# A change to a kernel

A Trainium2 kernel in Tile for eight cores. Each change is traced through the code before it is run; then its result is given, and at the end why.

## The inputs

From the reference program:

~~~python
kernel_name = 'mk_hybrid_d1_jaxref_r8_8b4b0c'
~~~

The reference program's inputs, by name, type and shape, before any split over the cores:

~~~text
L0_attn_a_query: bfloat16 [4, 512, 256]
L0_attn_a_key: bfloat16 [2, 256, 256]
L0_attn_a_value: bfloat16 [2, 256, 256]
L0_attn_a_Wqkv: bfloat16 [768, 256]
L0_attn_a_Wproj: bfloat16 [256, 256]
L0_attn_a_bproj: bfloat16 [256]
L0_attn_b_Wq: bfloat16 [256, 2048]
L0_attn_b_Wk: bfloat16 [256, 2048]
L0_attn_b_Wv: bfloat16 [256, 2048]
L0_attn_b_Wb: bfloat16 [256, 16]
L0_attn_b_bb: bfloat16 [16]
L0_attn_b_Wg: bfloat16 [256, 2048]
L0_attn_b_Wo: bfloat16 [2048, 256]
L0_attn_b_qconv_w: bfloat16 [2048, 4]
L0_attn_b_qconv_b: bfloat16 [2048]
L0_attn_b_kconv_w: bfloat16 [2048, 4]
L0_attn_b_kconv_b: bfloat16 [2048]
L0_attn_b_qn_w: bfloat16 [128]
L0_attn_b_qn_b: bfloat16 [128]
L0_attn_b_kn_w: bfloat16 [128]
L0_attn_b_kn_b: bfloat16 [128]
L0_ffn_w1: bfloat16 [256, 256]
L0_ffn_w3: bfloat16 [256, 256]
L0_ffn_w2: bfloat16 [256, 256]
L0_ffn_wr: bfloat16 [8, 256]
~~~

## The kernel

This version passes the check below. Parts that the changes do not touch are left out, as marked.

~~~python
import numpy as np
import ml_dtypes
from concourse import mybir, bass
from concourse.libnrt import PhysicalAddress, get_dma_mask_from_physical, logical_to_physical_core_id
from concourse.kernels.custom_comms.operand import DstId, remote_transfer
BF = mybir.dt.bfloat16
F32 = mybir.dt.float32
ACT = mybir.ActivationFunctionType
ALU = mybir.AluOpType
# ... lines 10 to 15 stand in the diff
        "L0_attn_b_Wk": (None, "hbm"),
        "L0_attn_b_Wv": (None, "hbm"),
        "L0_attn_b_Wg": (None, "hbm"),
        "L0_attn_b_Wo": ("hbm", None),
        "L0_attn_b_Wb": (None, "hbm"),
        "L0_attn_b_bb": ("hbm",),
        "L0_attn_b_qconv_w": ("hbm", None),
        "L0_attn_b_qconv_b": ("hbm",),
# ... lines 24 to 26 left out
def p2p(cc, tc, sem, plan, waits):
    for arm in tc.SwitchCoreId([mybir.EngineType.Pool], n=512):
# ... lines 29 to 34 left out
        else:
            taken = 0
            transfers = []
            for d, src, dst, n_eng in sends:
# ... lines 39 to 41 left out
                assert len(mine) == n_eng
                mask = sum(1 << e for e in mine)
                taken |= mask
                pa = PhysicalAddress.from_phys(pd)
                assert pa.rid == arm.pa.rid
                transfers.append(remote_transfer(
                    dst_ids=[DstId(rid=pa.rid, pnc=pa.pnc)], dma_engine_mask=mask,
                    remote_sem=sem.sem, src=src, dst=dst))
# ... lines 50 to 53 left out
def kernel(tc, ins, outs):
# ... lines 55 to 58 left out
    V, S, G, T = nc.vector, nc.scalar, nc.gpsimd, nc.tensor
# ... lines 60 to 80 left out
    es = contextlib.ExitStack()
    with es:
        cst = es.enter_context(tc.sbuf_pool(name="cst", bufs=1))
        wk = es.enter_context(tc.sbuf_pool(name="wk", bufs=2))
        esa = contextlib.ExitStack()
        pa_ = esa.enter_context(tc.sbuf_pool(name="pa", bufs=1))
# ... lines 87 to 89 left out
        def load_x(b, eng):
            eng.dma_start(out=xall[:, 2 * b:2 * b + 2, :],
                          in_=x[b, bass.ds(half * 256, 256), :].rearrange("(q p) d -> p q d", p=128))
        for a, eng in ((0, nc.scalar), (1, nc.sync)):
            eng.dma_start(out=wraw[:, a, :], in_=wqkv_d[2 * a:2 * a + 2, bass.ds(bq * 48, 48), :])
        for b in range(4):
            load_x(b, nc.scalar if b % 2 == 0 else nc.sync)
        ident = cst.tile([128, 128], BF, name="ident")
        G.memset(ident[:], 1.0)
        G.affine_select(out=ident[:], in_=ident[:], pattern=[[1, 128]], compare_op=ALU.is_equal, fill=0.0, base=0, channel_multiplier=-1)
        def load(name, shape, src, dt=BF, eng=None):
            t = cst.tile(shape, dt, name=name)
# ... lines 102 to 104 left out
        for nm, key in (("wproj", "L0_attn_a_Wproj"), ("w1", "L0_ffn_w1"), ("w3", "L0_ffn_w3"), ("w2", "L0_ffn_w2")):
# ... lines 106 to 116 left out
        xown = load("xown", [128, 2, 256], x.rearrange("b s d -> (b s) d")[bass.ds(pid * 256, 256), :].rearrange("(q p) d -> p q d", p=128))
        bproj = load("bproj", [128, 256], ins["L0_attn_a_bproj"][:].unsqueeze(0).broadcast_to([128, 256]))
        flags = load("flags", [128, 2], c_flag[bass.ds(pid, 1), :].broadcast_to([128, 2]), F32)
# ... lines 120 to 135 left out
        recv = cst.tile([128, 2, 512], BF, name="recv")
        kout = cst.tile([128, 8, 512], BF, name="kout")
        kvo = [pa_.tile([128, 2, 392], BF, name=f"kvo{i}") for i in range(2)]
        kvp = [pa_.tile([128, 2, 392], BF, name=f"kvp{i}") for i in range(2)]
        zeros = cst.tile([128, 272], BF, name="zeros")
        V.memset(zeros[:], 0.0)
        neghalf = cst.tile([128, 16], F32, name="neghalf")
        V.memset(neghalf[:], -0.5)
        epst = cst.tile([128, 1], F32, name="epst")
        V.memset(epst[:], EPS)
        onesb = cst.tile([128, 1], BF, name="onesb")
# ... lines 147 to 155 left out
        def layernorm(src, n, dst, pool, tag):
            P = src(0).shape[0]
            st = pool.tile([P, n, 6], F32, name=tag + "_st")
            mv = pool.tile([P, n, 2], F32, name=tag + "_mv")
            rs = pool.tile([P, n, 1], F32, name=tag + "_rs")
            for i in range(n):
                V.bn_stats(out=st[:, i, :], in_=src(i))
                V.bn_aggr(out=mv[:, i, :], in_=st[:, i, :])
            V.tensor_scalar(out=rs[:], in0=mv[:, :, 1:2], scalar1=EPS, scalar2=None, op0=ALU.add)
            G.tensor_tensor(out=rs[:], in0=rs[:], in1=neghalf[:P, 0:n].unsqueeze(2), op=ALU.pow)
            for i in range(n):
                V.tensor_scalar(out=dst(i), in0=src(i), scalar1=mv[:, i, 0:1], scalar2=rs[:, i, :],
                                op0=ALU.subtract, op1=ALU.mult)
# ... lines 169 to 175 left out
        def kv_tile(b, own, n):
            t = (kvo if own else kvp)[b // 2][:, b % 2, :]
            return t[:, 128 * n:128 * n + 128], t[:, 256 + 68 * n:324 + 68 * n].rearrange("p (j e) -> p j e", e=17)
        for b in range(4):
            for n in range(2):
                G.memset(kv_tile(b, True, n)[1][:, :, 16:17], 1.0)
        ctxn = cst.tile([128, 2, 256], BF, name="ctxn")
        ctxT = cst.tile([128, 2, 256], BF, name="ctxT")
        x1 = cst.tile([128, 2, 256], F32, name="x1")
        QM = {}
        wT = {}
        esq = contextlib.ExitStack()
        psa = esq.enter_context(tc.psum_pool(name="psa", bufs=1))
        def tb(shape, dt=F32):
            return psa.tile(list(shape), dt, name="tb", bufs=2)
        esm = contextlib.ExitStack()
        esm.enter_context(tc.manual_schedule(engines={mybir.EngineType.PE, mybir.EngineType.Activation, mybir.EngineType.DVE, mybir.EngineType.Pool}))
        rden = cst.tile([128, 4, 2, 4, 1], F32, name="rden")
        cpb = [psa.tile([128, 2, 2, 4, 17], F32, name=f"cps{i}") for i in range(2)]
# ... lines 195 to 199 left out
        wsum = wk.tile([96, 2, 1], F32, name="wsum")
        V.reduce_sum(out=wsum[:], in_=wraw[:], axis=AX.X)
        V.tensor_scalar(out=wsum[:], in0=wsum[:], scalar1=1.0 / 256, scalar2=None, op0=ALU.mult)
        wcen = pa_.tile([96, 2, 256], BF, name="wcen")
        for a in range(2):
            V.tensor_scalar(out=wcen[:, a, :], in0=wraw[:, a, :], scalar1=wsum[:, a, :], scalar2=None, op0=ALU.subtract)
        pt = tb((128, 2, 192), BF)
        for a in range(2):
            for k in range(2):
                T.transpose(pt[:, k, 96 * a:96 * a + 96], wcen[:, a, 128 * k:128 * k + 128], ident[:96, :96])
        wqkvT = pa_.tile([128, 2, 192], BF, name="wqkvT")
        for c in range(3):
            V.tensor_copy(out=wqkvT[:, :, 64 * c:64 * c + 64].rearrange("p k (j e) -> p k j e", e=16),
                          in_=pt[:].rearrange("p k (j r) -> p k j r", r=48)[:, :, :, 16 * c:16 * c + 16])
        RS, XP = {}, {}
        def prep_x(b):
            pt = tb((128, 2, 2, 128), BF)
            for i in range(2):
                for k in range(2):
                    T.transpose(pt[:, k, i, :], xall[:, 2 * b + i, 128 * k:128 * k + 128], ident[:])
            XP[b] = pt
        def prep_stats(b):
            st = wk.tile([128, 2, 6], F32, name="lna_st")
            mv = wk.tile([128, 2, 2], F32, name="lna_mv")
            rs = wk.tile([128, 2, 1], F32, name="lna_rs", bufs=4)
            for i in range(2):
                V.bn_stats(out=st[:, i, :], in_=xall[:, 2 * b + i, :])
            for i in range(2):
                V.bn_aggr(out=mv[:, i, :], in_=st[:, i, :])
            V.tensor_scalar(out=rs[:], in0=mv[:, :, 1:2], scalar1=EPS, scalar2=None, op0=ALU.add)
            G.tensor_tensor(out=rs[:], in0=rs[:], in1=neghalf[:, 0:2].unsqueeze(2), op=ALU.pow)
            RS[b] = rs
        def prep_xg(b):
            xg = wk.tile([128, 2, 256], BF, name="xg")
            V.tensor_copy(out=xg[:], in_=XP[b][:].rearrange("p k i t -> p k (i t)"))
            XP[b] = xg
        def prep_qkv(b):
            xg, qk = XP[b], qkt[b % 2]
            pk = tb((128, 2, 192))
# ... lines 239 to 241 left out
            r4 = RS[b][:].unsqueeze(3).broadcast_to([128, 2, 4, 16])
            def src(c):
                return pk[:, :, 64 * c:64 * c + 64].rearrange("p i (j e) -> p i j e", e=16)
            for c in range(2):
                V.tensor_tensor(out=qk[:, 2 * c:2 * c + 2, :].rearrange("p i (j f) -> p i j f", f=32)[:, :, :, 0:16],
                                in0=src(c), in1=r4, op=ALU.mult)
            for i in range(2):
                V.tensor_tensor(out=kv_tile(b, True, i)[1][:, :, 0:16], in0=src(2)[:, i], in1=r4[:, i], op=ALU.mult)
        def prep_t(b):
            pt = tb((128, 4, 128), BF)
            for i in range(4):
                T.transpose(pt[:, i, :], qkt[b % 2][:, i, :], ident[:])
            V.tensor_copy(out=kvo[b // 2][:, b % 2, 0:256], in_=pt[:, 2:4, :].rearrange("p i t -> p (i t)"))
            qs = wk.tile([128, 256], BF, name="qsa")
            V.tensor_copy(out=qs[:], in_=pt[:, 0:2, :].rearrange("p i t -> p (i t)"))
            QM[b] = pa_.tile([128, 4, 256], BF, name=f"QM{b}")
            for j in range(4):
                V.tensor_scalar(out=QM[b][:, j, :], in0=qs[:], scalar1=hmask[:, j:j + 1], scalar2=None, op0=ALU.mult)
        CPS = [cpb[b // 2][:, b % 2] for b in range(4)]
        PE = {}
        units = [(b, own, n) for own in (True, False) for b in range(4) for n in range(2)]
        def u_scores(u):
            b, own, n = units[u]
            ps = psa.tile([128, 4, 256], F32, name="sps", bufs=2)
            for jp in range(2):
                T.matmul(ps[:, 2 * jp:2 * jp + 2, :], kv_tile(b, own, n)[0], QM[b][:, 2 * jp:2 * jp + 2, :], start=True, stop=True)
            pe = wk.tile([128, 4, 256], BF, name="pexp", bufs=3)
            S.activation(out=pe[:], in_=ps[:], func=ACT.Exp, scale=0.25)
            PE[u] = pe
        def u_values(u):
            b, own, n = units[u]
            for j in range(4):
                for q in range(2):
                    T.matmul(CPS[b][:, q, j, :], PE[u][:, j, 128 * q:128 * q + 128], kv_tile(b, own, n)[1][:, j, :],
                             start=False, stop=(not own and n == 1), skip_group_check=True)
        def normalise(b, cps):
# ... lines 278 to 283 stand in the diff
                T.transpose(pt[:, q, :], ctxn[:, q, 128 * k:128 * k + 128], ident[:])
            V.tensor_copy(out=ctxT[:, k, :], in_=pt[:].rearrange("p q t -> p (q t)"))
        def small_weight(nm, alloc, copy):
            pt = alloc((128, 2, 256), BF)
            for k in range(2):
                for o in range(2):
                    T.transpose(pt[:, k, 128 * o:128 * o + 128], wsmall[nm][:, o, 128 * k:128 * k + 128], ident[:])
            wT[nm] = cst.tile([128, 2, 256], BF, name=nm + "T")
            copy(out=wT[nm][:], in_=pt[:])
        def router_weight(alloc, copy):
            pt = alloc((128, 2, 8), BF)
            for k in range(2):
                T.transpose(pt[:, k, :], wr_raw[:, 128 * k:128 * k + 128], ident[:8, :8])
            copy(out=wrT[:], in_=pt[:])
# ... lines 298 to 301 left out
        diag = cst.tile([128, 2, 8, 4, 128], BF, name="diag")
        def constants_b():
            nvf = cst.tile([128, 4], F32, name="nvf")
            G.tensor_copy(out=nvf[:], in_=nv[:])
            vec = cst.tile([128, 4], F32, name="vec")
            G.tensor_tensor(out=vec[:, 0:1], in0=nvf[:, 0:1], in1=nvf[:, 2:3], op=ALU.mult)
            G.tensor_tensor(out=vec[:, 1:2], in0=nvf[:, 2:3], in1=nvf[:, 1:2], op=ALU.mult)
            G.tensor_tensor(out=vec[:, 2:3], in0=nvf[:, 0:1], in1=nvf[:, 3:4], op=ALU.mult)
            pw = cst.tile([128, 128], F32, name="pw")
            G.tensor_scalar(out=pw[:], in0=projm, scalar1=vec[:, 0:1], scalar2=None, op0=ALU.mult)
            gvb = cst.tile([128, 128], F32, name="gvb")
            G.tensor_copy(out=gvb[:], in_=vec[:, 1:2].broadcast_to([128, 128]))
            bqb = cst.tile([128, 128], F32, name="bqb")
            G.tensor_copy(out=bqb[:], in_=nvf[:, 1:2].broadcast_to([128, 128]))
            def m(pcm, i):
                if i == 0:
                    T.matmul(pcm[:, 0:128], projm, pw[:], start=True, stop=True)
                elif i == 1:
                    T.matmul(pcm[:, 128:256], gvb[:], projm, start=True, stop=True)
                else:
                    T.matmul(pcm[:, 256:257], projm, vec[:, 2:3], start=True, stop=True)
                    T.matmul(pcm[:, 257:258], bqb[:], nvf[:, 3:4], start=True, stop=True)
            return nvf, m
        def constants_c(nvf, pcm):
            cms = cst.tile([128, 258], F32, name="cms")
            S.copy(out=cms[:], in_=pcm[:, 0:258])
            cadd = cst.tile([128, 2], F32, name="cadd")
            G.tensor_scalar(out=cadd[:], in0=cms[:, 256:258], scalar1=1.0 / 128, scalar2=None, op0=ALU.mult)
            G.tensor_scalar(out=cmat[:], in0=cms[:, 0:128], scalar1=cadd[:, 0:1], scalar2=None, op0=ALU.add)
            for h in range(4):
# ... lines 332 to 341 stand in the diff
                lambda r: [(r ^ 1, kvo[i][:].rearrange("p b c -> p (b c)"), kvp[i][:].rearrange("p b c -> p (b c)"), 8)],
                lambda r: None)
        for b in range(2):
            prep_x(b)
            prep_stats(b)
            prep_xg(b)
        clear(4)
# ... lines 349 to 355 left out
        for b in range(4):
# ... lines 357 to 369 left out
            if b == 2:
                cc.wait_inc(s_k0, 8, acquire=[kvp[0][:]])
                send_kv(1, s_k1)
                cwf = cst.tile([128, 2, 8, 4], F32, name="cwf")
                G.tensor_copy(out=cwf[:], in_=cw[:])
                G.tensor_copy(out=cbf[:], in_=cb[:])
                cc.wait_inc(s_k1, 8, acquire=[kvp[1][:]])
                nvf, cmm = constants_b()
            if b < 3:
                u_values(2 * b + 1)
        for u in range(7, 16):
            if u + 1 < 16:
                u_scores(u + 1)
# ... lines 383 to 399 stand in the diff
        qx = pb.tile([128, 8, 512], BF, name="qs")
        gx = pb.tile([128, 8, 512], BF, name="gs")
        vx = pb.tile([128, 4, 1024], BF, name="vs")
        ya = [pb.tile([128, 4, 128], BF, name=f"ya{g}") for g in range(2)]
# ... lines 404 to 448 stand in the diff
            dl = wk.tile([128, 2, 1], F32, name="dl")
# ... lines 450 to 484 stand in the diff
            return py
        def xmov(k):
            return xT[:, :, k, :]
        def gate(h):
            pg = bank()
# ... lines 490 to 501 stand in the diff
        def stage_p(c):
            h, i = tiles[c]
# ... lines 504 to 512 stand in the diff
                       (r ^ 1, xflat, xT[:, r % 2, :, :].rearrange("p k t -> p (k t)"), 8)],
# ... lines 514 to 551 stand in the diff
                T.matmul(pgf[:, h, :], bw["Wg"][:, k, 128 * h:128 * h + 128], xfix[:, k, :], start=k == 0, stop=k == 1)
        S.activation(out=gx[:, :, 0:8], in_=pgf[:], func=ACT.Silu)
        pz = bank((128, 4, 8))
        for n in range(4):
            for k in range(2):
                T.matmul(pz[:, n, :], xT[:, n // 2, k, 128 * (n % 2):128 * (n % 2) + 128], wb[:, k, :], start=k == 0, stop=k == 1)
# ... lines 558 to 568 stand in the diff
            sqs[c] = sq
        def stage_s(c):
            h, i = tiles[c]
            for j, t in ((0, dsts[i][:, h, :]), (1, sqs[c][:])):
                for n in range(4):
                    T.matmul(stat[:, n, h, i, j:j + 1], t[:, 128 * n:128 * n + 128], onesb[:], start=True, stop=True)
        mean = pb.tile([128, 4, 8, 2], F32, name="mean")
        var = pb.tile([128, 4, 8, 2], F32, name="var")
        sgm = pb.tile([128, 4, 8, 2], F32, name="sgm")
        lnv = pb.tile([128, 4, 8, 2], F32, name="lnv")
        def variance(g):
            s = slice(4 * g, 4 * g + 4)
            V.tensor_scalar(out=mean[:, :, s], in0=stat[:, :, s, :, 0], scalar1=1.0 / 128, scalar2=None, op0=ALU.mult)
            m2 = wk.tile([128, 4, 4, 2], F32, name="m2")
            V.tensor_tensor(out=m2[:], in0=mean[:, :, s], in1=mean[:, :, s], op=ALU.mult)
            V.scalar_tensor_tensor(out=var[:, :, s], in0=stat[:, :, s, :, 1], scalar=1.0 / 128, in1=m2[:], op0=ALU.mult, op1=ALU.subtract)
            V.tensor_scalar(out=var[:, :, s], in0=var[:, :, s], scalar1=0.0, scalar2=EPS, op0=ALU.max, op1=ALU.add)
        def sigma(g):
            s = slice(4 * g, 4 * g + 4)
            G.tensor_tensor(out=sgm[:, :, s], in0=var[:, :, s], in1=half32[:].rearrange("p (n h i) -> p n h i", n=4, h=4), op=ALU.pow)
        def rows_a(g):
            s = slice(4 * g, 4 * g + 4)
            V.tensor_tensor(out=ya[g][:, :, 0:4], in0=sgm[:, :, s, 1], in1=mean[:, :, s, 1], op=ALU.subtract)
            V.tensor_copy(out=ya[g][:, :, 4:8], in_=sgm[:, :, s, 0])
        def rows_b(g):
            s = slice(4 * g, 4 * g + 4)
            rowt = wk.tile([128, 4, 4], F32, name="rowt")
            V.scalar_tensor_tensor(out=rowt[:], in0=lnv[:, :, s, 0], scalar=-0.5, in1=cum[:, :, s], op0=ALU.mult, op1=ALU.subtract)
            V.tensor_copy(out=yb[g][:, :, 0:4], in_=rowt[:])
            V.scalar_tensor_tensor(out=xcol[:, :, s], in0=lnv[:, :, s, 1], scalar=-0.5, in1=xcol[:, :, s], op0=ALU.mult, op1=ALU.add)
            r1 = wk.tile([128, 4, 4], F32, name="r1")
            V.tensor_tensor(out=r1[:], in0=rowt[:], in1=yb[g][:, :, 0:4], op=ALU.subtract)
            V.tensor_copy(out=yb[g][:, :, 4:8], in_=r1[:])
            V.tensor_tensor(out=yb[g][:, :, 8:12], in0=r1[:], in1=yb[g][:, :, 4:8], op=ALU.subtract)
        def rows_t(y, r):
            pt = bank((128, 512), BF)
            for n in range(4):
                T.transpose(pt[:, 128 * n:128 * n + 128], y[:, n, :], ident[:])
            V.tensor_copy(out=r[:], in_=pt[:])
        def recenter(h):
            pk = bank()
            T.matmul(pk[:], selk[:, h % 4, :], ra[h // 4][:], start=True, stop=True)
            V.tensor_tensor(out=kx[:, h, :], in0=pk[:], in1=kx[:, h, :], op=ALU.add)
        z = pb.tile([128, 4, 8], F32, name="z")
        sp = pb.tile([128, 4, 8], F32, name="sp")
# ... lines 614 to 620 stand in the diff
            T.matmul(pc[:, 4:7, :], onesf[:], sp[:, 0:3, :], start=True, stop=True)
            V.tensor_copy(out=cum[:], in_=pc[:, 0:4, :])
            for m in range(3):
                V.tensor_tensor(out=cum[:, m + 1:4, :], in0=cum[:, m + 1:4, :],
                                in1=pc[:, 4 + m:5 + m, :].broadcast_to([128, 3 - m, 8]), op=ALU.add)
# ... lines 626 to 666 stand in the diff
        def decay(h):
            pr = bank()
            T.matmul(pr[:], selrow[:, h % 4, :], rb[h // 4][:], start=True, stop=True)
            dt = wk.tile([128, 1280], BF, name="dt", bufs=3)
            for i in range(4):
                S.activation(out=dt[:, OFF[i]:OFF[i] + 512 - 128 * i], in_=pr[:, 128 * i:512], func=ACT.Exp, bias=xcol[:, i, h:h + 1])
            for base in (0, 896):
                step = 512 if base == 0 else 128
                dv = dt[:, base:base + 2 * step].rearrange("p (b c) -> p b c", b=2)[:, :, 0:128]
                G.affine_select(out=dv, in_=dv, pattern=[[0, 2], [1, 128]], compare_op=ALU.is_ge, fill=0.0, base=0, channel_multiplier=-1)
            dts[h] = dt
        def query(h):
            pq = bank()
            T.matmul(pq[:], cmat[:], qx[:, h, :], start=True, stop=False)
            T.matmul(pq[:], gm[:, h % 4, :], ra[h // 4][:], start=False, stop=True)
            qt = wk.tile([128, 512], BF, name="qt")
            S.copy(out=qt[:], in_=pq[:])
            qts[h] = qt
        def scores(h):
            pas = [bank(), bank(), bank((128, 256))]
# ... lines 687 to 690 left out
            mt = wk.tile([128, 1280], BF, name="mt")
            for b, (lo, hi) in enumerate(SEG):
                V.tensor_tensor(out=mt[:, lo:hi], in0=pas[b][:], in1=dts[h][:, lo:hi], op=ALU.mult)
            mts[h] = mt
        def values(h):
            po = bank()
            for i in range(4):
                T.matmul(po[:, 128 * i:512], vx[:, i, 128 * h:128 * h + 128], mts[h][:, OFF[i]:OFF[i] + 512 - 128 * i],
                         start=i == 0, stop=i == 3, skip_group_check=True)
# ... lines 700 to 711 stand in the diff
                T.matmul(pso[n // 2][:, n % 2, :], ogs[h][:, 128 * n:128 * n + 128], wo[:, h, :],
                         start=h == 0 and n % 2 == 0, stop=h == 7, skip_group_check=True)
        for h in range(8):
            scores(h)
            if h + 1 < 8:
                query(h + 1)
            if h == 0:
# ... lines 719 to 730 stand in the diff
        S.activation(out=dummy[:], in_=ogs[7][0:1, 0:1], func=ACT.Silu)
        project(7)
        attb = pb.tile([128, 2, 512], BF, name="attb")
        V.tensor_copy(out=attb[:, 0, :], in_=pso[0][:].rearrange("p q o -> p (q o)"))
        S.copy(out=attb[:, 1, :], in_=pso[1][:].rearrange("p q o -> p (q o)"))
        p2p(cc, tc, s_rc,
            lambda r: [(r, attb[:, r % 2, :], recv[:, r % 2, :], 8),
# ... lines 738 to 749 stand in the diff
        kv = kout[:].rearrange("p r (q d) -> p r q d", q=2)
        nc.sync.dma_start(out=ov[8:128, 0, 0, :], in_=kv[8:128, 0, 0, :])
        nc.scalar.dma_start(out=ov[:, 0, 1, :], in_=kv[:, 0, 1, :])
        nc.sync.dma_start(out=ov[:, 1:8, :, :], in_=kv[:, 1:8, :, :])
        part2 = ffn(xnT2)
        cc.remote_dma_broadcast_einops(pall2[:], part2[:].rearrange("p o e -> p (o e)"), remote_sem=s_p2, repeat="R p f -> S p R f")
        cc.wait_inc(s_p2, 16, acquire=[pall2[:]])
        py = ffn_rows(pall2)
        orow = wk.tile([8, 256], BF, name="orow")
        V.tensor_tensor(out=orow[:], in0=py[:], in1=x3[0:8, 0, :], op=ALU.add)
        nc.sync.dma_start(out=out[0, 0:8, :], in_=orow[:])
~~~

## The check

Each version is built for the chip and then run in the instruction-level simulator with its race detector on. The run must end, and the outputs must be finite and agree with the reference within bounds. A version can fail by a data race, a semaphore race, a deadlock, NaN or inf, wrong values, a read of memory that it has not written, or a refusal by the build. The simulator fills memory that was never written with NaN and refuses most reads of bytes that still belong to an earlier tile. Tile gives a tile its slot at its first write; tiles of one tag take their slots in the order in which the code first writes them, while other ready work may be reordered; a deadlock over slots is found when the kernel is built. The race detector takes semaphore waits and drains, with what follows from them, as order. Queue order serves between TensorE's matmuls and transposes, except in the row-tile case below; on another engine it does not order a compute instruction's write after an earlier compute instruction's read, whatever the distance. It also counts as data races, when nothing orders them, two engines on one PSUM bank and 32-partition quadrant, reads included; two matmuls from different row tiles of one tiling mode into one bank and quadrant; and two Pool instructions in which different Q7 cores both read or both write the same 16 partitions, the cores being counted from each operand's start partition. A wait on an engine's compute instruction covers its earlier compute instructions. Most reads of SBUF or PSUM bytes last written under another tensor's name are refused, padding included.

## Change 1, to the kernel above

~~~diff
--- before.py
+++ after.py
@@ -10,6 +10,7 @@
 AX = mybir.AxisListType
 GROUPS = [list(range(8))]
 EPS = 1e-5
+SAFE = 1e25
 def input_shard_spec():
     return {
         "L0_attn_b_Wq": (None, "hbm"),
@@ -278,6 +279,9 @@
             V.reciprocal(out=rden[:, b], in_=cps[:, :, :, 16:17])
             V.tensor_tensor(out=ctxn[:, :, 64 * b:64 * b + 64].rearrange("p q (j e) -> p q j e", e=16), in0=cps[:, :, :, 0:16],
                             in1=rden[:, b].broadcast_to([128, 2, 4, 16]), op=ALU.mult)
+        chk = cst.tile([128, 4, 2, 4, 1], F32, name="chk")
+        def check(b, cps):
+            V.tensor_tensor(out=chk[:, b], in0=cps[:, :, :, 16:17], in1=rden[:, b], op=ALU.max)
         def ctx_t(k, alloc):
             pt = alloc((128, 2, 128), BF)
             for q in range(2):
@@ -332,10 +336,12 @@
                 G.tensor_scalar(out=gm[:, h, :], in0=cms[:, 128:256], scalar1=cadd[:, 1:2], scalar2=msk[:, h:h + 1],
                                 op0=ALU.add, op1=ALU.mult)
         tiles = [(h, i) for h in range(8) for i in (1, 0)]
-        def diagonals(c):
-            h, i = tiles[c]
-            for t in range(4):
+        todo = [(c, t) for c in range(16) for t in range(4)]
+        def diagonals(n):
+            for c, t in todo[:n]:
+                h, i = tiles[c]
                 V.tensor_scalar(out=diag[:, i, h, t, :], in0=ident[:], scalar1=cwf[:, i, h, t:t + 1], scalar2=None, op0=ALU.mult)
+            del todo[:n]
         xpb = cst.tile([128, 2, 256], F32, name="xpb")
         def send_kv(i, sem):
             p2p(cc, tc, sem,
@@ -383,17 +389,97 @@
             u_values(u)
             if u >= 9 and u % 2 == 1:
                 normalise((u - 8) // 2, CPS[(u - 8) // 2])
+                check((u - 8) // 2, CPS[(u - 8) // 2])
             if u == 8:
                 small_weight("wproj", tb, V.tensor_copy)
             if u == 9:
                 V.tensor_tensor(out=xpb[:], in0=xown[:], in1=bproj[:].unsqueeze(1).broadcast_to([128, 2, 256]), op=ALU.add)
             if u == 13:
                 ctx_t(0, tb)
-            if 9 <= u < 15:
-                diagonals(u - 9)
+            if u in (9, 10, 11):
+                small_weight(("w1", "w3", "w2")[u - 9], tb, V.tensor_copy)
+            if u == 12:
+                router_weight(tb, V.tensor_copy)
+            if 12 <= u < 15:
+                diagonals(4)
+        cmax = cst.tile([128, 1], F32, name="cmax")
+        V.reduce_max(out=cmax[:], in_=chk[:].rearrange("p b q j o -> p (b q j o)"), axis=AX.X)
+        bad = cst.tile([128, 1], BF, name="bad")
+        V.tensor_scalar(out=bad[:], in0=cmax[:], scalar1=SAFE, scalar2=None, op0=ALU.is_gt)
         ctx_t(1, tb)
+        pbad = tb((1, 1))
+        T.matmul(pbad[:], bad[:], onesb[:], start=True, stop=True)
+        nbad = cst.tile([1, 1], mybir.dt.int32, name="nbad")
+        S.copy(out=nbad[:], in_=pbad[:])
         esq.close()
         esm.close()
+        psb = es.enter_context(tc.psum_pool(name="psb", bufs=1))
+        def bank(shape=(128, 512), dt=F32):
+            return psb.tile(list(shape), dt, name="bk", bufs=8)
+        es.enter_context(tc.manual_schedule(engines={mybir.EngineType.PE, mybir.EngineType.Activation, mybir.EngineType.DVE}))
+        x1q = [x1[:, q, :] for q in range(2)]
+        def project_a(q):
+            po = bank((128, 256))
+            for k in range(2):
+                T.matmul(po[:], ctxT[:, k, 128 * q:128 * q + 128], wT["wproj"][:, k, :], start=k == 0, stop=k == 1)
+            V.tensor_tensor(out=x1[:, q, :], in0=po[:], in1=xpb[:, q, :], op=ALU.add)
+        def ln_t(xt, dst, make):
+            xnb = [wk.tile([128, 256], BF, name=f"ffx{q}") for q in range(2)]
+            st = [wk.tile([128, 6], F32, name=f"ln_st{q}") for q in range(2)]
+            mv = [wk.tile([128, 2], F32, name=f"ln_mv{q}") for q in range(2)]
+            rs = [wk.tile([128, 1], F32, name=f"ln_rs{q}") for q in range(2)]
+            def power(q):
+                V.tensor_scalar(out=rs[q][:], in0=mv[q][:, 1:2], scalar1=EPS, scalar2=None, op0=ALU.add)
+                G.tensor_tensor(out=rs[q][:], in0=rs[q][:], in1=neghalf[:, 0:1], op=ALU.pow)
+            make(0)
+            V.bn_stats(out=st[0][:], in_=xt[:, 0, :])
+            make(1)
+            V.bn_aggr(out=mv[0][:], in_=st[0][:])
+            power(0)
+            V.bn_stats(out=st[1][:], in_=xt[:, 1, :])
+            V.bn_aggr(out=mv[1][:], in_=st[1][:])
+            power(1)
+            for q in range(2):
+                V.tensor_scalar(out=xnb[q][:], in0=xt[:, q, :], scalar1=mv[q][:, 0:1], scalar2=rs[q][:],
+                                op0=ALU.subtract, op1=ALU.mult)
+            for q in range(2):
+                pt = bank((128, 2, 128), BF)
+                for k in range(2):
+                    T.transpose(pt[:, k, :], xnb[q][:, 128 * k:128 * k + 128], ident[:])
+                V.tensor_copy(out=dst[:, :, 128 * q:128 * q + 128], in_=pt[:])
+        xnT1 = cst.tile([128, 2, 256], BF, name="xnT1")
+        ln_t(x1, xnT1, project_a)
+        unsafe = nc.values_load(nbad[0:1, 0:1], min_val=0, max_val=128)
+        with tc.If(unsafe > 0):
+            cflat = ctxn[:].rearrange("p q c -> p (q c)")
+            with tc.For_i(0, 8, 1) as i:
+                for b in range(4):
+                    ps = bank()
+                    for own in (True, False):
+                        t = (kvo if own else kvp)[b // 2][:, b % 2, 0:256]
+                        T.matmul(ps[:, 0 if own else 256:256 if own else 512],
+                                 QM[b][:].rearrange("p j t -> p (j t)")[:, bass.ds(i * 128, 128)], t, start=True, stop=True)
+                    neg = wk.tile([128, 1], F32, name="gneg")
+                    V.reduce_max(out=neg[:], in_=ps[:], axis=AX.X)
+                    V.tensor_scalar(out=neg[:], in0=neg[:], scalar1=-0.25, scalar2=None, op0=ALU.mult)
+                    pr = wk.tile([128, 4, 128], BF, name="gprob")
+                    S.activation(out=pr[:].rearrange("p n k -> p (n k)"), in_=ps[:], func=ACT.Exp, scale=0.25, bias=neg[:])
+                    pt = bank((128, 4, 128), BF)
+                    for n in range(4):
+                        T.transpose(pt[:, n, :], pr[:, n, :], ident[:])
+                    prT = wk.tile([128, 4, 128], BF, name="gprobT")
+                    V.tensor_copy(out=prT[:], in_=pt[:])
+                    pc = bank((128, 17))
+                    for n in range(4):
+                        kv = (kvo if n < 2 else kvp)[b // 2][:, b % 2, :]
+                        T.matmul(pc[:], prT[:, n, :], kv[:, bass.ds((i // 2) * 17 + (256 + 68 * (n % 2)), 17)], start=n == 0, stop=n == 3)
+                    rd = wk.tile([128, 1], F32, name="grd")
+                    V.reciprocal(out=rd[:], in_=pc[:, 16:17])
+                    V.tensor_scalar(out=cflat[:, bass.ds((i % 2) * 256 + (i // 2) * 16 + 64 * b, 16)], in0=pc[:, 0:16],
+                                    scalar1=rd[:], scalar2=None, op0=ALU.mult)
+            for k in range(2):
+                ctx_t(k, bank)
+            ln_t(x1, xnT1, project_a)
         esa.close()
         pb = es.enter_context(tc.sbuf_pool(name="pb", bufs=1, reuse_waits="tile"))
         kx = pb.tile([128, 8, 512], BF, name="ks")
@@ -404,45 +490,28 @@
         yb = [pb.tile([128, 4, 128], BF, name=f"yb{g}") for g in range(2)]
         ra = [pb.tile([128, 512], BF, name=f"ra{g}") for g in range(2)]
         rb = [pb.tile([128, 512], BF, name=f"rb{g}") for g in range(2)]
-        pre = [pb.tile([128, 516], BF, name=f"pre{i}") for i in range(4)]
+        AHEAD = 6
+        pre = [pb.tile([128, 516], BF, name=f"pre{i}") for i in range(AHEAD + 2)]
         for t in ya + yb:
             G.memset(t[:], 0.0)
         for t in pre:
             G.memset(t[:, 0:4], 0.0)
-        psb = es.enter_context(tc.psum_pool(name="psb", bufs=1))
-        def bank(shape=(128, 512), dt=F32):
-            return psb.tile(list(shape), dt, name="bk", bufs=8)
-        es.enter_context(tc.manual_schedule(engines={mybir.EngineType.PE, mybir.EngineType.Activation, mybir.EngineType.DVE}))
         dummy = cst.tile([1, 1], F32, name="dummy")
-        S.activation(out=dummy[:], in_=rden[0:1, 3, 1, 3, :], func=ACT.Silu)
-        for q in range(2):
-            po = bank((128, 256))
-            for k in range(2):
-                T.matmul(po[:], ctxT[:, k, 128 * q:128 * q + 128], wT["wproj"][:, k, :], start=k == 0, stop=k == 1)
-            V.tensor_tensor(out=x1[:, q, :], in0=po[:], in1=xpb[:, q, :], op=ALU.add)
-        small_weight("w1", bank, S.copy)
-        small_weight("w3", bank, S.copy)
-        router_weight(bank, S.copy)
-        small_weight("w2", bank, S.copy)
-        def ln_t(xt, dst, tag):
-            xnb = wk.tile([128, 2, 256], BF, name="ffx")
-            layernorm(lambda i: xt[:, i, :], 2, lambda i: xnb[:, i, :], wk, tag)
-            pt = bank((128, 2, 256), BF)
+        S.activation(out=dummy[:], in_=epst[0:1, :], func=ACT.Silu)
+        def ffn(xnT, fill=(lambda: None,) * 3):
+            ph = [bank((128, 2, 128)) for q in range(2)]
+            pl = bank((128, 2, 8))
+            h1 = [wk.tile([128, 2, 128], BF, name=f"h1{q}") for q in range(2)]
+            h2 = [wk.tile([128, 256], BF, name=f"h2{q}") for q in range(2)]
             for q in range(2):
-                for k in range(2):
-                    T.transpose(pt[:, k, 128 * q:128 * q + 128], xnb[:, q, 128 * k:128 * k + 128], ident[:])
-            V.tensor_copy(out=dst[:], in_=pt[:])
-        def ffn(xnT, mid=lambda: None):
-            ph = bank((128, 2, 256))
-            for o in range(2):
-                for k in range(2):
-                    T.matmul(ph[:, o, :], wT["w1"][:, k, 128 * o:128 * o + 128], xnT[:, k, :], start=k == 0, stop=k == 1)
-            pl = bank((128, 2, 8))
-            for q in range(2):
+                for o in range(2):
+                    for k in range(2):
+                        T.matmul(ph[q][:, o, :], wT["w1"][:, k, 128 * o:128 * o + 128], xnT[:, k, 128 * q:128 * q + 128],
+                                 start=k == 0, stop=k == 1)
                 for k in range(2):
                     T.matmul(pl[:, q, :], xnT[:, k, 128 * q:128 * q + 128], wrT[:, k, :], start=k == 0, stop=k == 1)
-            h1 = wk.tile([128, 2, 256], BF, name="h1")
-            S.activation(out=h1[:], in_=ph[:], func=ACT.Silu)
+                S.activation(out=h1[q][:], in_=ph[q][:], func=ACT.Silu)
+            fill[0]()
             m8 = wk.tile([128, 2, 8], F32, name="m8")
             for q in range(2):
                 V.max(out=m8[:, q, :], in_=pl[:, q, :])
@@ -450,35 +519,33 @@
             V.tensor_tensor(out=dl[:], in0=m8[:, :, 0:1], in1=m8[:, :, 1:2], op=ALU.subtract)
             th = wk.tile([128, 2, 1], F32, name="th")
             S.activation(out=th[:], in_=dl[:], func=ACT.Tanh, scale=0.5)
-            g12 = wk.tile([128, 2, 2], F32, name="g12")
-            V.tensor_scalar(out=g12[:, :, 0:1], in0=th[:], scalar1=0.5, scalar2=0.5, op0=ALU.mult, op1=ALU.add)
-            V.tensor_scalar(out=g12[:, :, 1:2], in0=th[:], scalar1=-0.5, scalar2=0.5, op0=ALU.mult, op1=ALU.add)
-            gk = wk.tile([128, 2, 2, 8], BF, name="gk")
+            eq = wk.tile([128, 2, 2, 8], F32, name="eq")
+            for k in range(2):
+                V.tensor_tensor(out=eq[:, k], in0=pl[:], in1=m8[:, :, k:k + 1].broadcast_to([128, 2, 8]), op=ALU.is_equal)
+            es_ = wk.tile([128, 2, 8], F32, name="eqs")
+            V.tensor_tensor(out=es_[:], in0=eq[:, 0], in1=eq[:, 1], op=ALU.add)
+            ed = wk.tile([128, 2, 8], F32, name="eqd")
+            V.tensor_tensor(out=ed[:], in0=eq[:, 0], in1=eq[:, 1], op=ALU.subtract)
+            V.tensor_tensor(out=ed[:], in0=ed[:], in1=th[:].broadcast_to([128, 2, 8]), op=ALU.mult)
+            gt = wk.tile([128, 2, 8], BF, name="gt")
+            V.tensor_tensor(out=gt[:], in0=ed[:], in1=es_[:], op=ALU.add)
             for q in range(2):
+                ph2 = bank((128, 256))
                 for k in range(2):
-                    V.tensor_scalar(out=gk[:, k, q, :], in0=pl[:, q, :], scalar1=m8[:, q, k:k + 1], scalar2=g12[:, q, k:k + 1],
-                                    op0=ALU.is_equal, op1=ALU.mult)
-            gt = wk.tile([128, 2, 8], BF, name="gt")
-            V.tensor_tensor(out=gt[:], in0=gk[:, 0], in1=gk[:, 1], op=ALU.add)
-            h2 = wk.tile([128, 2, 256], BF, name="h2")
-            ph2 = bank((128, 2, 256))
-            for q in range(2):
-                for k in range(2):
-                    T.matmul(ph2[:, q, :], h1[:, k, 128 * q:128 * q + 128], wT["w3"][:, k, :], start=k == 0, stop=k == 1)
-            S.activation(out=h2[:], in_=ph2[:], func=ACT.Silu)
-            mid()
+                    T.matmul(ph2[:], h1[q][:, k, :], wT["w3"][:, k, :], start=k == 0, stop=k == 1)
+                S.activation(out=h2[q][:], in_=ph2[:], func=ACT.Silu)
+            fill[1]()
             part = wk.tile([128, 2, 8], F32, name="fpart")
             pp = bank((128, 2, 8))
             for o in range(2):
                 for q in range(2):
-                    T.matmul(pp[:, o, :], h2[:, q, 128 * o:128 * o + 128], gt[:, q, :], start=q == 0, stop=q == 1)
-            V.tensor_copy(out=part[:], in_=pp[:])
+                    T.matmul(pp[:, o, :], h2[q][:, 128 * o:128 * o + 128], gt[:, q, :], start=q == 0, stop=q == 1)
+            fill[2]()
+            V.tensor_scalar(out=part[:], in0=pp[:], scalar1=0.5, scalar2=None, op0=ALU.mult)
             return part
         def ffn_rows(pall):
-            tot = wk.tile([128, 16], F32, name="tot")
-            V.reduce_sum(out=tot[:], in_=pall[:].rearrange("p r c -> p c r"), axis=AX.X)
             totb = wk.tile([128, 2, 8], BF, name="totb")
-            V.tensor_copy(out=totb[:], in_=tot[:].rearrange("p (o e) -> p o e", o=2))
+            V.reduce_sum(out=totb[:].rearrange("p o e -> p (o e)"), in_=pall[:].rearrange("p r c -> p c r"), axis=AX.X)
             py = bank((8, 256))
             for k in range(2):
                 T.matmul(py[:], totb[:, k, :], wT["w2"][:, k, :], start=k == 0, stop=k == 1)
@@ -490,12 +557,12 @@
             for k in range(2):
                 T.matmul(pg[:], bw["Wg"][:, k, 128 * h:128 * h + 128], xmov(k), start=k == 0, stop=k == 1)
             S.activation(out=gx[:, h, :], in_=pg[:], func=ACT.Silu)
-        def vproj(n, c):
+        def vproj(n, c, copy):
             pv = bank()
             for k in range(2):
                 T.matmul(pv[:], xT[:, n // 2, k, 128 * (n % 2):128 * (n % 2) + 128],
                          bw["Wv"][:, k, 512 * c:512 * c + 512], start=k == 0, stop=k == 1)
-            V.tensor_copy(out=vx[:, n, 512 * c:512 * c + 512], in_=pv[:])
+            copy(out=vx[:, n, 512 * c:512 * c + 512], in_=pv[:])
         dsts = {1: kx, 0: qx}
         wnm = {1: "Wk", 0: "Wq"}
         sqs = {}
@@ -504,9 +571,7 @@
             pp = bank()
             for k in range(2):
                 T.matmul(pp[:], bw[wnm[i]][:, k, 128 * h:128 * h + 128], xmov(k), start=k == 0, stop=k == 1)
-            V.tensor_copy(out=pre[c % 4][:, 4:516], in_=pp[:])
-        xnT1 = cst.tile([128, 2, 256], BF, name="xnT1")
-        ln_t(x1, xnT1, "lnf")
+            (V.tensor_copy if c % 2 else S.copy)(out=pre[c % (AHEAD + 2)][:, 4:516], in_=pp[:])
         xflat = xnT1[:].rearrange("p k t -> p (k t)")
         p2p(cc, tc, s_xt,
             lambda r: [(r, xflat, xT[:, r % 2, :, :].rearrange("p k t -> p (k t)"), 8),
@@ -514,38 +579,63 @@
             lambda r: None)
         cc.remote_dma_broadcast_einops(xrows[:], x1[0:8, 0, :], remote_sem=s_xr, repeat="R p f -> S p R f")
         cc.wait_inc(s_xt, 16, acquire=[xT[:]])
-        part1 = ffn(xnT1, lambda: [gate(h) for h in range(2)])
+        def fill_a():
+            diagonals(2)
+        def fill_b():
+            for h in range(2):
+                gate(h)
+            diagonals(4)
+        def fill_c():
+            for h in range(2, 5):
+                gate(h)
+        part1 = ffn(xnT1, (fill_a, fill_b, fill_c))
         cc.remote_dma_broadcast_einops(pall1[:], part1[:].rearrange("p o e -> p (o e)"), remote_sem=s_p1, repeat="R p f -> S p R f")
         cc.wait_inc(s_xr, 16, acquire=[xrows[:]])
         cc.wait_inc(s_p1, 16, acquire=[pall1[:]])
-        for h in range(2, 5):
-            gate(h)
+        diagonals(6)
+        stage_p(0)
         py = ffn_rows(pall1)
         x2r = wk.tile([8, 1, 256], F32, name="x2r")
         V.tensor_tensor(out=x2r[:, 0, :], in0=py[:], in1=xrows[:, 0, :], op=ALU.add)
-        xr = wk.tile([8, 1, 256], BF, name="xr")
-        layernorm(lambda i: x2r[:, i, :], 1, lambda i: xr[:, i, :], wk, "lnr")
+        yfl = wk.tile([8, 256], F32, name="yfl")
+        xr = wk.tile([8, 256], BF, name="xr")
+        str_ = wk.tile([8, 6], F32, name="lnr_st")
+        mvr = wk.tile([8, 2], F32, name="lnr_mv")
+        rsr = wk.tile([8, 1], F32, name="lnr_rs")
+        V.bn_stats(out=str_[:], in_=x2r[:, 0, :])
+        V.bn_aggr(out=mvr[:], in_=str_[:])
+        V.tensor_scalar(out=rsr[:], in0=mvr[:, 1:2], scalar1=EPS, scalar2=None, op0=ALU.add)
+        G.tensor_tensor(out=rsr[:], in0=rsr[:], in1=neghalf[:8, 0:1], op=ALU.pow)
+        diagonals(3)
+        V.tensor_scalar(out=xr[:], in0=x2r[:, 0, :], scalar1=mvr[:, 0:1], scalar2=rsr[:], op0=ALU.subtract, op1=ALU.mult)
         for h in range(5, 8):
             gate(h)
-        for c in range(2):
+        for c in range(1, 3):
             stage_p(c)
         pt = bank((128, 2, 8), BF)
         for k in range(2):
-            T.transpose(pt[:, k, :], xr[:, 0, 128 * k:128 * k + 128], ident[:8, :8])
+            T.transpose(pt[:, k, :], xr[:, 128 * k:128 * k + 128], ident[:8, :8])
         dlt = wk.tile([128, 2, 8], F32, name="dlt")
         V.tensor_tensor(out=dlt[:], in0=pt[:], in1=xT[:, 0, :, 0:8], op=ALU.subtract)
         xfix = wk.tile([128, 2, 8], BF, name="xfix")
         for k in range(2):
             V.scalar_tensor_tensor(out=xfix[:, k, :], in0=dlt[:, k, :], scalar=flags[:, 1:2], in1=xT[:, 0, k, 0:8],
                                    op0=ALU.mult, op1=ALU.add)
+        for c in range(3, AHEAD):
+            stage_p(c)
         V.tensor_copy(out=xT[:, 0, :, 0:8], in_=xfix[:])
-        pfx = bank((128, 2, 8))
-        for c in range(2):
+        pfx = bank((128, AHEAD, 8))
+        for c in range(AHEAD):
             h, i = tiles[c]
             for k in range(2):
                 T.matmul(pfx[:, c, :], bw[wnm[i]][:, k, 128 * h:128 * h + 128], xfix[:, k, :], start=k == 0, stop=k == 1)
-        for c in range(2):
+        for c in range(AHEAD):
             V.tensor_copy(out=pre[c][:, 4:12], in_=pfx[:, c, :])
+        V.tensor_scalar(out=yfl[:], in0=py[:], scalar1=flags[0:8, 0:1], scalar2=None, op0=ALU.mult)
+        V.tensor_tensor(out=x1[0:8, 0, :], in0=x1[0:8, 0, :], in1=yfl[:], op=ALU.add)
+        for n in (1, 2):
+            for c in range(2):
+                vproj(n, c, S.copy if c else V.tensor_copy)
         pgf = bank((128, 8, 8))
         for h in range(8):
             for k in range(2):
@@ -558,11 +648,11 @@
         stat = psb.tile([128, 4, 8, 2, 2], F32, name="bk", bufs=8)
         def stage_c(c):
             h, i = tiles[c]
-            if c + 6 < 16:
-                diagonals(c + 6)
+            diagonals(3)
+            assert not todo or todo[0][0] > c
             pc = bank()
             for t in range(4):
-                T.matmul(pc[:], diag[:, i, h, t, :], pre[c % 4][:, 1 + t:513 + t], start=t == 0, stop=t == 3)
+                T.matmul(pc[:], diag[:, i, h, t, :], pre[c % (AHEAD + 2)][:, 1 + t:513 + t], start=t == 0, stop=t == 3)
             S.activation(out=dsts[i][:, h, :], in_=pc[:], func=ACT.Silu, bias=cbf[:, i, h:h + 1])
             sq = wk.tile([128, 512], BF, name="sq", bufs=4)
             V.tensor_tensor(out=sq[:], in0=dsts[i][:, h, :], in1=dsts[i][:, h, :], op=ALU.mult)
@@ -614,7 +704,6 @@
         cum = pb.tile([128, 4, 8], F32, name="cum")
         xcol = pb.tile([128, 4, 8], F32, name="xcol")
         V.tensor_tensor(out=z[:], in0=pz[:], in1=bbr[:].unsqueeze(1).broadcast_to([128, 4, 8]), op=ALU.add)
-        S.activation(out=sp[:], in_=z[:], func=ACT.Softplus)
         def cumulate():
             pc = bank((128, 7, 8))
             T.matmul(pc[:, 0:4, :], tri, sp[:], start=True, stop=True)
@@ -626,41 +715,41 @@
             V.tensor_tensor(out=xcol[:], in0=cum[:], in1=z[:], op=ALU.add)
             V.tensor_tensor(out=xcol[:], in0=xcol[:], in1=sp[:], op=ALU.subtract)
         for c in range(18):
-            if c + 2 < 16:
-                stage_p(c + 2)
             if c < 16:
                 stage_c(c)
+            if c + AHEAD < 16:
+                stage_p(c + AHEAD)
             if c >= 2:
                 stage_s(c - 2)
-            if c == 3:
+            if c == 2:
+                S.activation(out=sp[:], in_=z[:], func=ACT.Softplus)
+            if c == 4:
                 cumulate()
                 pcm = bank((128, 260))
-            if 4 <= c < 7:
-                cmm(pcm, c - 4)
-            if c == 7:
+            if 5 <= c < 8:
+                cmm(pcm, c - 5)
+            if c == 8:
                 constants_c(nvf, pcm)
-            if c == 4:
-                yfl = wk.tile([8, 256], F32, name="yfl")
-                V.tensor_scalar(out=yfl[:], in0=py[:], scalar1=flags[0:8, 0:1], scalar2=None, op0=ALU.mult)
-                V.tensor_tensor(out=x1[0:8, 0, :], in0=x1[0:8, 0, :], in1=yfl[:], op=ALU.add)
             if c == 9:
                 variance(0)
                 sigma(0)
-            if c == 13:
+            if c in (10, 11):
+                vproj(3, c - 10, S.copy)
+            if c in (12, 13):
+                vproj(0, c - 12, S.copy)
+            if c == 14:
                 rows_a(0)
-            if c == 14:
                 rows_t(ya[0], ra[0])
             if c == 15:
-                S.activation(out=lnv[:, :, 0:4], in_=var[:, :, 0:4], func=ACT.Ln)
-                rows_b(0)
-            if c >= 14:
-                vproj(c - 14, 0)
+                S.preload_act_table_set("natural_log_exp_and_others")
+                recenter(0)
+            if c == 16:
+                recenter(1)
         variance(1)
-        S.activation(out=lnv[:, :, 4:8], in_=var[:, :, 4:8], func=ACT.Ln)
-        rows_t(yb[0], rb[0])
-        recenter(0)
-        vproj(0, 1)
-        vproj(1, 1)
+        S.activation(out=lnv[:], in_=var[:], func=ACT.Ln)
+        S.activation(out=sgm[:, :, 4:8], in_=lnv[:, :, 4:8], func=ACT.Exp, scale=0.5)
+        recenter(2)
+        recenter(3)
         OFF = (0, 512, 1024, 896)
         SEG = ((0, 512), (512, 1024), (1024, 1280))
         dts, qts, mts, ogs = {}, {}, {}, {}
@@ -700,12 +789,11 @@
             og = wk.tile([128, 512], BF, name="og")
             V.tensor_tensor(out=og[:], in0=po[:], in1=gx[:, h, :], op=ALU.mult)
             ogs[h] = og
+        rows_b(0)
+        rows_t(yb[0], rb[0])
         query(0)
         decay(0)
-        vproj(2, 1)
-        vproj(3, 1)
         decay(1)
-        recenter(1)
         pso = [psb.tile([128, 2, 256], F32, name="bk", bufs=8) for i in range(2)]
         def project(h):
             for n in range(4):
@@ -719,12 +807,12 @@
                 rows_b(1)
                 rows_t(yb[1], rb[1])
             if h == 1:
-                S.activation(out=sgm[:, :, 4:8], in_=lnv[:, :, 4:8], func=ACT.Exp, scale=0.5)
                 rows_a(1)
                 rows_t(ya[1], ra[1])
             if h + 2 < 8:
                 decay(h + 2)
-                recenter(h + 2)
+                if h + 2 >= 4:
+                    recenter(h + 2)
             if h >= 1:
                 project(h - 1)
             values(h)
@@ -738,12 +826,14 @@
                        (r ^ 1, attb[:, 1 - r % 2, :], recv[:, r % 2, :], 8)],
             lambda r: (16, [recv[:]]))
         x3 = cst.tile([128, 2, 256], F32, name="x3")
-        V.tensor_tensor(out=x3[:].rearrange("p q o -> p (q o)"), in0=recv[:, 0, :], in1=recv[:, 1, :], op=ALU.add)
-        V.tensor_tensor(out=x3[:], in0=x3[:], in1=x1[:], op=ALU.add)
         x3b = cst.tile([128, 512], BF, name="x3b")
-        S.copy(out=x3b[:], in_=x3[:].rearrange("p q o -> p (q o)"))
+        def make_x3(q):
+            s = slice(256 * q, 256 * q + 256)
+            V.tensor_tensor(out=x3[:, q, :], in0=recv[:, 0, s], in1=recv[:, 1, s], op=ALU.add)
+            V.tensor_tensor(out=x3[:, q, :], in0=x3[:, q, :], in1=x1[:, q, :], op=ALU.add)
+            S.copy(out=x3b[:, s], in_=x3[:, q, :])
         xnT2 = cst.tile([128, 2, 256], BF, name="xnT2")
-        ln_t(x3, xnT2, "lnf")
+        ln_t(x3, xnT2, make_x3)
         cc.remote_dma_broadcast_einops(kout[:], x3b[:], remote_sem=s_out, repeat="R p f -> S p R f")
         cc.wait_inc(s_out, 16, acquire=[kout[:]])
         ov = out.rearrange("b (h q p) d -> p (b h) q d", q=2, p=128)
~~~

### Trace

**Step 1. Inventory, in diff order.**
- `SAFE`, `chk` [128,4,2,4,1] and `check`, which reads cps (PSUM) and `rden`.
- `diagonals(n)` now pops from `todo` (64 pairs) instead of taking a tile index.
- u loop: w1, w3, w2 and router transposes move to tag `tb`; 12 diagonals are built there.
- `cmax`, `bad`, `pbad` (tag `tb`), `nbad` int32; pool `psb` opens earlier.
- `project_a` and `ln_t` with per-q tiles; `tc.If` holding a `For_i` with `gneg`, `gprob`, `gprobT`, `grd`.
- `pre` grows from 4 to 8 tiles; `ffn` is split by q with three fills; `ffn_rows` reduces straight into bf16 `totb`.
- `vproj` takes a copy engine; `stage_p` runs 6 ahead; `yfl` and the `x1` update move up.
- Main loop: Softplus, cumulate, cmm, vproj, recenter and Ln move; the tail uses `make_x3`.

**Step 2. Is all of `chk` written before `reduce_max`?** `check` runs at odd u≥9: u=9,11,13,15 give b=0,1,2,3, so all four slices are written. Each follows `normalise`, which writes `rden[:, b]`. Operands are [128,2,4,1], one in PSUM and one in SBUF, which is within VectorE's limit of one PSUM tensor input. Then `bad` [128,1] against `onesb` [128,1] gives [1,1]. ScalarE copies it from PSUM to SBUF as int32, a count from 0 to 128 that matches `max_val=128`. An overflowed denominator gives inf > 1e25, which sets the flag. Nothing is unwritten.

**Step 3. `diagonals`: does each convolution find its diag?** The pops are 4×3=12 (u=12..14), `fill_a` 2, `fill_b` 4, then 6, then 3: 27 in all. `stage_c(c)` pops 3 more first, giving 30+3c. At c=0 the head of `todo` is entry 30, tile 7>0. At c=6 it is entry 48, tile 12>6. At c=11, 63 are done and the head is tile 15>11. At c=12 the list is empty. The assert holds on every trip, and four taps per tile exist before use. `cwf` is written at b==2, before any of it.

**Step 4. `pre` ring.** `stage_p(0..5)` fills slots 0..5. Trip c reads pre[c%8], then `stage_p(c+6)` writes pre[(c+6)%8], last read by tile c-2. At c=0 slot 6 is fresh; at c=2 slot 0 was read by tile 0; at c=9 tile 15 goes to slot 7, read by tile 7. The columns 0:4 of all eight are zeroed by `for t in pre`. The first six tiles used unfixed xT, and `pre[c][:, 4:12]` is patched for c<6 from `pfx` [128,6,8]. Tiles 6..15 are projected after xT is fixed. Values stay right.

**Step 5. vx coverage.** n=1,2 with both c follow the fix; c=10,11 do n=3; c=12,13 do n=0. All eight blocks are written before `values(0)`, and n=0 reads the fixed columns.

**Step 6. Does `py` holding a bank jam tag `bk`?** After `py` is first written come 3 gates, stage_p(1,2), pt, stage_p(3..5) and pfx, 10 tiles, before `yfl` reads it. If slots went strictly round, the eighth would wait for a read queued behind it. Slots come from a free pool, however, and the old code held `py` to c==4, past more tiles than that, and built. Live tiles here are `py` plus a few short ones, under 8. In `ffn`, `ph` takes two, `pl` one, then `ph2`, `pp` and gates, each evacuated in turn. In the main loop `stat`, `pcm` and transient banks stay under 8.

**Step 7. `ffn` values.** Old gates were 0.5±0.5·th. New `gt` = (eq0−eq1)·th + (eq0+eq1), twice the old sum, and `part` is scaled by 0.5. These are equal. Groups in `pl`, `ph[q]` and `pp` open and complete one after another, so a later start flag clears bits of finished sums only; the Trainium skill's PSUM page says the clear leaves data alone.

**Step 8. `totb`.** `V.reduce_sum(out=totb...)` sums 8 ranks into bf16 where `tot` was F32. VectorE computes in fp32 internally, so the value is rounded once, as the old copy did. Whether a builder check against a low-precision reduction output is waived depends on context set in lines left out; it stays open as a risk.

**Step 9. Row statistics order.** variance(0) at c==9 follows stage_s(7), which completes heads 0..3. `rows_a(0)` at c=14 has `sgm` from Pool. recenter(0) at 15 has `ra[0]` and comes after stage_s for head 0. `lnv[:]` is taken after variance(1), then sgm 4:8, then `rows_b(0)`, `rb[0]` and decay. `ra[1]` is made at h==1; recenter(4) is at h=2 and query(4) at h=3. recenter runs once each: 0..3 early, 4..7 in the loop. Softplus at c=2 precedes cumulate at 4; cmm at 5,6,7 precedes constants_c at 8, and query(0) comes later. No reader is early.

**Step 10. Guarded block.** `kvo`, `kvp` and `QM` are in `pa`, closed by `esa.close()` after the block. QM offsets reach 896+128=1024. kv offsets reach 3·17+256+68+17=392, the tile's width. cflat reaches 256+48+192+16=512. All fit. `x1` and `xnT1` are rewritten in full before the sends. With ordinary inputs the branch is skipped, and both tiles were already written outside it.

**Step 11. `x1` update and tail.** The `x1` add moves ahead of the loop but still comes in code after the broadcast that reads `x1[0:8, 0, :]`, so Tile sees the same write-after-read pair. `make_x3(0)` and `(1)` both run inside `ln_t`, so `x3b` is whole before its broadcast.

**Step 12. Space.** `pre` adds 4·1032=4128 B, and gprob and gprobT 4 KiB with two slots. The growth is modest and the total cannot be formed from the printed lines.

**Step 13. Forecast.** No printed line gives a race, cycle or wrong value. The riskiest new access is the early `stage_p` on unfixed xT, closed by `V.tensor_copy(out=pre[c][:, 4:12], in_=pfx[:, c, :])` over `range(AHEAD)`. The main residual risk is a builder refusal, either of the bf16 `reduce_sum` or of the conditional loop inside manual scheduling. A pass is expected.

Verdict before the run: it passes the check (chance of passing: 68 in 100).

### Result

The version was refused by the build.

~~~text
ValueError: Not accumulating in float32! This might be a precision bug. Fix or silence `with nc.allow_low_precision(reason=...):`
~~~

## Trying a fix

Step 8 left this open: "Not accumulating in float32!" answers the `V.reduce_sum` of `ffn_rows`, whose output `totb` is BF. The repair tried here is to reduce into a float32 tile and round afterwards. The other printed reductions, `wsum`, `cmax` and `neg`, already write F32.

~~~diff
--- before.py
+++ after.py
@@ -546,5 +546,7 @@
         def ffn_rows(pall):
             totb = wk.tile([128, 2, 8], BF, name="totb")
-            V.reduce_sum(out=totb[:].rearrange("p o e -> p (o e)"), in_=pall[:].rearrange("p r c -> p c r"), axis=AX.X)
+            tot = wk.tile([128, 16], F32, name="tot")
+            V.reduce_sum(out=tot[:], in_=pall[:].rearrange("p r c -> p c r"), axis=AX.X)
+            V.tensor_copy(out=totb[:], in_=tot[:].rearrange("p (o e) -> p o e", o=2))
             py = bank((8, 256))
             for k in range(2):
~~~

The sum again lands in F32 `tot`, and `V.tensor_copy` rounds it once to `totb`, as in the version that passed. `tot` takes 64 bytes a partition, under 128 with the two slots of `wk` before padding, and its readers follow it on VectorE. The remaining risk is a fault that the early refusal hid: the conditional loop under manual scheduling, the eight `bk` slots, or the total of SBUF. Chance of passing: 77 in 100.

The patched version passed the check.

The run confirms that the float32 sum with its rounding copy satisfies the build, and that nothing behind the refusal fails the check; the patched version was not run on a chip. The patch cures the fault and gives up one part of the change, the direct write into `totb`. "under 128 with the two slots" is wrong: two slots of 64 bytes are exactly 128. The message also names `nc.allow_low_precision(reason=...)`.

## Why change 1 failed

A `reduce_sum` whose output is not float32 is refused unless a low-precision allowance covers it; the rule comes from the message. Before the change the F32 tile `tot` protected `ffn_rows`. The objection is to the output dtype and not to the arithmetic: the Trainium skill's VectorE page gives float32 internal compute, so the direct form too would round the sum once.

On a chip. The build refuses this version, so no program exists and nothing reaches a chip.

The trace in hindsight. Step 8 found the line and then let it go. It argued that "VectorE computes in fp32 internally, so the value is rounded once", which answers whether the value is good and not whether the builder accepts a bf16 output. It then left the matter to "context set in lines left out", although no printed line opens a waiver.

Two printed facts pointed to refusal, though the statement of the check names only "a refusal by the build" and says nothing of precision. The diff deletes the F32 tile `tot` and its rounding copy, a pair that hints at a sum kept in float32 on purpose. The other printed `V.reduce_sum` writes `wsum`, also F32, so nothing printed showed a bf16 sum being accepted.

Step 13 named a builder refusal of the bf16 `reduce_sum` as part of the main residual risk, and still forecast a pass although no printed line had closed it. Its other doubt, the conditional loop under manual scheduling, stands in the patched version too, which passed. The counts in steps 3, 4, 6 and 10 hold on recounting.

To carry over. When a sum such as `reduce_sum` writes an output that is not float32, as when a change folds a float32 sum and its rounding copy into one, look for an `allow_low_precision` around it; sound rounding does not satisfy the builder's dtype check.
